# A change to a kernel

A Trainium2 kernel in raw Bass. Each change is traced through the code before it is run; then its result is given, and at the end why.

## The inputs

The reference program's inputs, by name, type and shape:

~~~text
x: float32 [16, 64, 256]
ctx_1024: float32 [16, 1601, 256]
L0_xattn_Wq: float32 [256, 256]
L0_xattn_bq: float32 [256]
L0_xattn_Wk: float32 [256, 256]
L0_xattn_bk: float32 [256]
L0_xattn_Wv: float32 [256, 256]
L0_xattn_bv: float32 [256]
L0_xattn_Wo: float32 [256, 256]
L0_xattn_bo: float32 [256]
L0_xattn_w1: float32 [64, 3]
L0_xattn_b1: float32 [64]
L0_xattn_w2: float32 [64, 64]
L0_xattn_b2: float32 [64]
L0_xattn_w3: float32 [1, 64]
L0_xattn_b3: float32 [1]
L0_attn_ln_g: float32 [256]
L0_attn_ln_b: float32 [256]
L0_attn_mix_w: float32 [256, 1, 3]
L0_attn_mix_b: float32 [256]
L0_attn_Wi: float32 [256, 256]
L0_attn_bi: float32 [256]
L0_attn_Wsin: float32 [256, 64]
L0_attn_bsin: float32 [64]
L0_attn_Wd: float32 [256, 64]
L0_attn_bd: float32 [64]
L0_attn_Wsel: float32 [256, 64]
L0_attn_bsel: float32 [64]
L0_attn_Wso: float32 [64, 256]
L0_attn_bso: float32 [256]
L0_attn_Wg: float32 [256, 256]
L0_attn_bg: float32 [256]
L0_attn_Wout: float32 [256, 256]
L0_attn_bout: float32 [256]
L0_ffn_w_gate: float32 [704, 256]
L0_ffn_w_up: float32 [704, 256]
L0_ffn_w_down: float32 [256, 704]
~~~

## The kernel

This version passes the check below. Parts that the changes do not touch are left out, as marked.

~~~python
from contextlib import ExitStack
import concourse.bass as bass
from concourse import mybir
ALU = mybir.AluOpType
ACT = mybir.ActivationFunctionType
AX = mybir.AxisListType
F32 = mybir.dt.float32
F32R = mybir.dt.float32r
I32 = mybir.dt.int32
P = 128
B = 16
SQ = 64
D = 256
DB = D // P
NTOK = B * SQ
TILES = NTOK // P
H = 16
HD = D // H
SK = 1601
NPAIR = H // 2
PPB = NPAIR // DB
# ... lines 22 to 26 left out
KTILES = (SK + P - 1) // P
KLAST = SK - (KTILES - 1) * P
GW = 4 * P
S1U = NCH * NPAIR
VU = (KTILES + 1) // 2
S2U = VU * PPB
DH = 64
SD = 64
# ... lines 35 to 37 left out
FC = FF // 2
# ... lines 39 to 41 left out
VR = D + D // 2
NKF = 2
LOG_T_MAX = 2.302585092994046
LOG_T_MIN = -LOG_T_MAX
STEPS = S1U
# ... lines 47 to 65 stand in the diff
    COL[_n] = sum(w for _, w in COL.values()), _w
NCOL = sum(w for _, w in COL.values())
NCST = 4
QN = 10
WQ_CALLS = 6
# ... lines 71 to 85 stand in the diff
            "c3g1", "dec", "dec2", "drive", "selh", "zero", "scan", "ss", "gg", "y0", "y1", "zm", "zt", "x2a", "x2",
            "bn4", "ag4", "xn4", "gate0", "up0", "gate1", "up1", "outs"]
TD = {n: i for i, n in enumerate(TD_STEPS)}
TD_N = len(TD_STEPS)
TA_STEPS = ["ht0", "ht1", "xst", "dec", "sel", "u0", "u1", "g0", "g1", "xq", "th0", "th1", "hq0", "hq1"]
TA = {n: i for i, n in enumerate(TA_STEPS)}
TA_N = len(TA_STEPS)
class Slot:
    def __init__(self, it, r, b=None):
        self.it, self.r, self.b = it, r, b
        self.first = 1 if b is None else 0
        self.par = r % 2
        self.tail = b is None or b >= 3
    def lin(self, k, c=0):
        return self.it * (2 * k) + (2 * k * self.first + k * self.r + c)
# ... lines 101 to 112 left out
        return s, (S2_AT.index(at) if at in S2_AT else S2U)
    def td(self, name):
        return self.tile(TD_N, 1 if name is None else TD[name] + 2)
    def ta(self, name):
        return self.tile(TA_N, TA[name] + 1)
    def tl(self, use):
        return self.tile(TL_USES, use + 1)
    def qc(self, call):
        return self.tile(2 * QN, QN * (WQ_CALLS + call + 1))
    def q32(self, off):
        return self.it * 128 + 128 * ((self.r + off) // 2 + 1 + self.first)
    def loads(self, w, off):
        return self.it * (16 * VU) + 16 * (VU * self.first + (VU * (self.r + off) + w) // 2 + 1)
    def context_at(self, step):
        return step in CTX_AT and self.has(*((-1, B - 2) if CTX_AT[step][1] else (0, B - 1)))
    def place(self, w, off):
        return (self.par + off + w) % NKF
# ... lines 130 to 153 stand in the diff
            if ok:
                got.append((step, self.pj(len(got)), what))
        return got
def need(eng, sem, value):
    if isinstance(value, int) and value <= 0:
        return
    eng.wait_ge(sem, value)
def run(eng, slot):
    for b in (-1, 0, 1, 2):
        slot(Slot((b - 1) // 2, 1 + (b - 1) % 2, b))
    with eng.bass.Fori(0, B // 2 - 2, engines=(eng.engine,), hint_back_edge=True) as it:
# ... lines 165 to 168 left out
def build(nc, t, q_dram, out):
    ctx = ExitStack()
    with ctx:
        def sb(name, shape, dt=F32):
            return ctx.enter_context(nc.sbuf_tensor(name, shape, dt))
        def ps(name):
            return ctx.enter_context(nc.psum_tensor(name, [P, 512], F32))
        def sem(name):
            return ctx.enter_context(nc.semaphore(name))
        ident = sb("ident", [P, P])
        blockmask = sb("blockmask", [P, 4])
        cst = sb("cst", [P, NCST])
        cols = sb("cols", [P, NCOL])
        bvs = sb("bvs", [P, DB, DB])
        bvp = sb("bvp", [P, DB])
        hmask = sb("hmask", [P, DB, H])
# ... lines 185 to 191 stand in the diff
        wst = sb("wst", [P, 3, DB, SD])
        wso = sb("wso", [SD, D])
        late = sb("late", [P, 2 * FT * D + DB * FF])
        gate_raw, up_raw = (late[:, FT * D * i:FT * D * (i + 1)].rearrange("p (a b) -> p a b", b=D) for i in range(2))
        qt = late[:, 0:DB * NTOK].rearrange("p (a b) -> p a b", b=NTOK)
        down_raw = late[:, 2 * FT * D:2 * FT * D + DB * FF].rearrange("p (a b) -> p a b", b=FF)
        gate_t, up_t = (sb(n, [P, DB, FF]) for n in ("gate_t", "up_t"))
        down_t = sb("down_t", [P, FT, D])
        stage = sb("stage", [P, NKF, DB, 2 * P])
        cr = sb("cr", [P, NKF, 2, DB, 2 * P], F32R)
        kt = [sb(f"kt{i}", [P, DB, SK + 1]) for i in range(2)]
        vt = [sb(f"vt{i}", [P, KTILES * VR]) for i in range(2)]
# ... lines 204 to 212 left out
        sx = sb("sx", [P, DB, P])
        shrow = sb("shrow", [P, DB, P], F32R)
# ... lines 215 to 219 left out
        w1b = pring[:, 3, 0:3 * DH].rearrange("p (a b) -> p a b", b=DH)
# ... lines 221 to 224 left out
        feat = [sb(f"feat{i}", [P, 3, NPAIR]) for i in range(2)]
# ... lines 226 to 229 left out
        hid = sb("hid", [DH, 2, H])
        lt = sb("lt", [P, 3, H])
# ... lines 232 to 258 left out
        pjp = ps("pjp")
        tlp = ps("tlp")
        consts_in = sem("consts_in")
        late_in = sem("late_in")
        xt_in = sem("xt_in")
        ctx_in = [sem(f"ctx_in{i}") for i in range(NKF)]
        ctx_hi, ctx_lo = sem("ctx_hi"), sem("ctx_lo")
        q_out = sem("q_out")
        q_in = [sem(f"q_in{i}") for i in range(2)]
        q_zero = sem("q_zero")
        ht_zero = sem("ht_zero")
        setup = sem("setup")
        setup_act = sem("setup_act")
        setup_pool = sem("setup_pool")
        setup_pe = sem("setup_pe")
# ... lines 274 to 279 stand in the diff
        vt_ones = sem("vt_ones")
        fin_c = sem("fin_c")
        qc = sem("qc")
        tl_full = sem("tl_full")
        wt_full, wt_out = sem("wt_full"), sem("wt_out")
        td = sem("td")
        tg = sem("tg")
        ta = sem("ta")
        out_done = sem("out_done")
        def col(name, k=0, n=P):
            return cols[0:n, COL[name][0] + k:COL[name][0] + k + 1]
# ... lines 291 to 294 left out
        def _(sp):
# ... lines 296 to 303 left out
            sp.dma_start(w1b[:, :, :], t["w1b"]).then_inc(consts_in, 16)
            sp.dma_start(cst[:, :], t["cst"][:, 0:NCST]).then_inc(consts_in, 16)
# ... lines 306 to 310 left out
            bias = t["cols"].rearrange("(n a i e) m -> i a e n m", n=2, a=2, i=2)
            for q in range(8):
# ... lines 313 to 315 left out
                sp.dma_start(wo[rows_, :, :], order[g, i, a, :, :, :]).then_inc(consts_in, 16)
                sp.dma_start(bvs[rows_, :, :], bias[i, a, :, :, lo:lo + DB]).then_inc(consts_in, 16)
            def load_context(w, place, batch):
                lo = 2 * P * w
                n = min(2 * P, SK - lo)
                sp.dma_start(stage[:, place, :, 0:n], t["ctx"][batch, :, lo:lo + n]
                             .rearrange("a (c p) k -> p (a c) k", p=P)).then_inc(ctx_in[place], 16)
# ... lines 323 to 327 left out
            def load_queries(par, start):
                src = q_dram[:, span(start, SQ)].rearrange("(g r d) n -> r d g n", g=DB, d=HD)
                for r in range(2 * PPB):
                    i = r % 2
                    sp.dma_start(qbd[par][HD * r:HD * r + HD, :, SQ * i:SQ * i + SQ], src[r, :, :, :]
                                 ).then_inc(q_in[par], 16)
            sp.wait_ge(q_zero, 1)
            load_queries(0, 0)
            def slot(s):
# ... lines 337 to 359 left out
                if s.b == 2:
                    sp.wait_ge(wt_out, WT_USES)
# ... lines 362 to 365 left out
        def _(pe):
            pe.wait_ge(consts_in, 16 * NCONST)
            banks = [s1p[0], s1p[1], s1p[2], s2p[0]]
            for k in range(4):
                g, half = k % 2, k // 2
                pe.wait_ge(setup, SETUP_LN + 4 * (half + 1))
                for j in range(4):
                    mm = nc.tensor.transpose(banks[k][:, P * j:P * j + P], xn[:, 4 * half + j, P * g:P * g + P],
                                             ident[:, :])
                mm.then_inc(setup_pe, 1)
            for k in range(4):
                g, half = k % 2, k // 2
                pe.wait_ge(setup_act, 4)
                for d in range(DB):
                    mm = nc.tensor.matmul(banks[k][:, :], wq[:, d, P * g:P * g + P],
                                          xnt[:, d, 512 * half:512 * half + 512], start=(d == 0), stop=(d == DB - 1))
                mm.then_inc(setup_pe, 1)
            pe.wait_ge(setup_act, 8)
# ... lines 384 to 426 stand in the diff
                lo, w = CH[c]
                if u == 0:
                    need(pe, q_in[s.par], s.q32(0))
                if u == (NCH - 1) * NPAIR:
                    need(pe, ks_ready, s.lin(1, 1))
                was, back = before(u)
                need(pe, s1_exp, s.lin(S1U, was + 1 - S1U * back))
                w += c == NCH - 1
                rows = slice(RT * r, RT * r + RT)
                nc.tensor.matmul(s1p[u % 3][:, 0:w], qbd[s.par][rows, g, :], kt[s.par][rows, g, lo:lo + w],
                                 start=True, stop=True).then_inc(s1_full, 1)
            def unit2(v):
                k = 2 * (v // PPB)
                return k, (v + 2) % PPB, [min(P, SK - P * (k + i)) for i in range(min(2, KTILES - k))]
            def scores2(s, units):
                for v in units:
# ... lines 443 to 449 stand in the diff
                                     shrow[rows, :, :].unsqueeze(1).to_broadcast([RT, n, DB, P]),
                                     start=True, stop=False, skip_group_check=True)
                for i in range(len(unit2(units[0])[2])):
                    for g in range(DB):
                        for v in units:
# ... lines 455 to 458 left out
                            mm = nc.tensor.matmul(s2p[v % 2][0:ms[i], at:at + P],
                                                  kt[1 - s.par][rows, g, lo:lo + ms[i]], q2bd[rows, g, :],
                                                  start=False, stop=True, skip_group_check=True)
                            if i == len(ms) - 1 and g == DB - 1:
                                mm.then_inc(s2_full, 1)
            def values(s, v):
                k, r, ms = unit2(v)
                if v == 0:
                    need(pe, vt_ones, 2)
                    need(pe, fin_c, s.lin(FIN_N, FIN_PV - 2 * FIN_N))
                need(pe, s2_exp, s.lin(S2U, v + 1 - S2U))
                for i in range(len(ms)):
                    for g in range(DB):
                        for j in range(2):
                            q = 2 * g + j
                            at = P * (DB * i + g) + SQ * j
                            mm = nc.tensor.matmul(pvp[32 * q:32 * q + 32, SQ * r:SQ * r + SQ],
                                                  vhead(1 - s.par, k + i, ms[i], g, r, j),
                                                  pring[0:ms[i], v % NPR, at:at + SQ],
# ... lines 478 to 484 stand in the diff
                    raw = (gate_raw, up_raw)[use // 3]
                    pe.wait_ge(qc, QN * (2 * (use // 3) + (1 if use % 3 == 0 else 2)))
                    need(pe, wt_out, use)
                    k = use % 3
                    for d in range(DB):
                        for j in range(2):
                            mm = nc.tensor.transpose(tlp[:, 2 * P * d + P * j:2 * P * d + P * j + P],
                                                     raw[:, 2 * k + j, P * d:P * d + P], ident[:, :])
                else:
                    pe.wait_ge(qc, QN * 6)
                    need(pe, wt_out, use)
                    k = use - 6
                    for j in range(2):
                        m = min(P, FF - P * (2 * k + j))
                        for d in range(DB):
                            mm = nc.tensor.transpose(tlp[0:m, D * j + P * d:D * j + P * d + P],
                                                     down_raw[:, d, P * (2 * k + j):P * (2 * k + j) + m], ident[:, :])
                mm.then_inc(wt_full, 1)
            def tail(s, pos):
                def blocks(w, rhs):
                    for g in range(DB):
                        for d in range(DB):
                            last = nc.tensor.matmul(tlp[:, P * g:P * g + P], w[:, d, P * g:P * g + P], rhs[:, d, :],
                                                    start=(d == 0), stop=(d == DB - 1))
                    return last
                if pos == T_AT["wo"]:
# ... lines 511 to 516 stand in the diff
                elif pos == T_AT["h_t"]:
                    need(pe, td, s.td("h0"))
                    for g in range(DB):
                        mm = nc.tensor.transpose(tlp[:, P * g:P * g + P], h0[:, P * g:P * g + P], ident[:, :])
                elif pos == T_AT["state"]:
                    need(pe, td, s.td("c3g1"))
                    need(pe, ta, s.ta("ht1"))
                    for k in range(3):
                        for d in range(DB):
                            mm = nc.tensor.matmul(tlp[0:SD, P * k:P * k + P], wst[:, k, d, :], mixt[:, d, :],
                                                  start=(d == 0), stop=(d == DB - 1))
                elif pos == T_AT["u"]:
                    need(pe, ta, s.ta("sel"))
                    mm = blocks(wi, mixt)
                elif pos == T_AT["g"]:
                    need(pe, ta, s.ta("u1"))
                    mm = blocks(wg2, mixt)
                elif pos == T_AT["y"]:
                    need(pe, ta, s.ta("g1"))
                    need(pe, td, s.td("ss"))
                    for g in range(DB):
                        mm = nc.tensor.matmul(tlp[:, P * g:P * g + P], wso[:, P * g:P * g + P], sdt[:, 5, :],
                                              start=True, stop=True)
                elif pos == T_AT["out"]:
                    need(pe, td, s.td("zt"))
                    for g in range(DB):
                        mm = nc.tensor.matmul(tlp[:, 0:D], zt[:, g, :], wout[:, g, :], start=(g == 0),
# ... lines 544 to 549 stand in the diff
                    c = 0 if pos == T_AT["gate0"] else 1
                    if c == 0:
                        need(pe, ta, s.ta("xq"))
                    else:
                        need(pe, td, s.td("up0"))
                    for d in range(DB):
                        mm = nc.tensor.matmul(tlp[:, 0:FC], xqt[:, d, :], gate_t[:, d, FC * c:FC * c + FC],
                                              start=(d == 0), stop=(d == DB - 1))
                elif pos in (T_AT["up0"], T_AT["up1"]):
                    c = 0 if pos == T_AT["up0"] else 1
                    need(pe, td, s.td(("gate0", "gate1")[c]))
                    for d in range(DB):
                        mm = nc.tensor.matmul(tlp[:, 0:FC], xqt[:, d, :], up_t[:, d, FC * c:FC * c + FC],
                                              start=(d == 0), stop=(d == DB - 1))
                elif pos in (T_AT["h_t0"], T_AT["h_t1"]):
# ... lines 565 to 569 left out
                    for j in range(4 if c == 0 else 2):
                        k = 4 * c + j
                        m = P if k < FT - 1 else FLAST
                        mm = nc.tensor.transpose(tlp[0:m, P * j:P * j + P], hb[:, P * k:P * k + m], ident[:, :])
                elif pos == T_AT["down"]:
                    need(pe, ta, s.ta("hq1"))
                    for k in range(FT):
                        m = P if k < FT - 1 else FLAST
                        mm = nc.tensor.matmul(tlp[:, 0:D], hqt[0:m, k, :], down_t[0:m, k, :], start=(k == 0),
                                              stop=(k == FT - 1))
                else:
                    return
                mm.then_inc(tl_full, 1)
# ... lines 583 to 590 stand in the diff
                            scores(s, step + 1)
# ... lines 592 to 605 stand in the diff
        @block.scalar
        def _(act):
            banks = [s1p[0], s1p[1], s1p[2], s2p[0]]
            for k in range(4):
                g, half = k % 2, k // 2
                act.wait_ge(setup_pe, k + 1)
                nc.scalar.activation(xnt[:, g, 512 * half:512 * half + 512], banks[k][:, :],
                                     ACT.Identity).then_inc(setup_act, 1)
            act.wait_ge(setup, SETUP_HALVES)
            for k in range(4):
                g, half = k % 2, k // 2
                act.wait_ge(setup_pe, 4 + k + 1)
# ... lines 618 to 635 stand in the diff
                    need(act, ks_ready, s.lin(1, 1))
                lo = 2 * P * w
                for g in range(DB):
# ... lines 639 to 644 stand in the diff
                    need(act, pj_full, s.after(("v", VU + w - NKF, 0)) if s.has(0, B) else 0)
                elif ("v", w - NKF, off) in [what for _, _, what in s.plan()]:
                    need(act, pj_full, s.after(("v", w - NKF, off)))
                else:
                    need(act, pj_full, s.prev().after(("v", w - NKF, 1)))
                nc.scalar.activation(cr[:, s.place(w, off), 0, :, :], stage[:, s.place(w, off), :, :],
                                     ACT.Identity).then_inc(ctx_hi, 1)
            def exp1(s, u):
                c, p = u // NPAIR, u % NPAIR
                w = CH[c][1]
                need(act, s1_max, s.lin(S1U, u + 1))
                was, back = before(u)
                need(act, s1_sum, s.lin(S1U, was + 1 - S1U * back))
                nc.scalar.activation(ering[:, u % 3, 0:w], s1p[u % 3][:, 0:w], ACT.Exp,
                                     bias=negm[s.par][:, p, c:c + 1]).then_inc(s1_exp, 1)
# ... lines 660 to 666 left out
            def weights(use):
                act.wait_ge(wt_full, use + 1)
                if use < 6:
                    dst = (gate_t, up_t)[use // 3]
                    lo = 2 * P * (use % 3)
                    w = min(2 * P, FF - lo)
                    nc.scalar.activation(dst[:, :, lo:lo + w],
                                         tlp[:, :].rearrange("p (d n) -> p d n", d=DB)[:, :, 0:w],
                                         ACT.Identity).then_inc(wt_out, 1)
                elif use < 8:
                    k = 2 * (use - 6)
                    nc.scalar.activation(down_t[:, k:k + 2, :].rearrange("p a b -> p (a b)"), tlp[:, :],
                                         ACT.Identity).then_inc(wt_out, 1)
                else:
                    nc.scalar.activation(down_t[:, 4, :], tlp[:, 0:D], ACT.Identity)
                    nc.scalar.activation(down_t[0:FLAST, 5, :], tlp[0:FLAST, D:2 * D],
                                         ACT.Identity).then_inc(wt_out, 1)
            def tail(s, pos):
                if pos == T_AT["h_t"] + 1:
                    need(act, tl_full, s.tl(1))
                    for g in range(DB):
                        nc.scalar.activation(ht[:, g, :, 1:SQ + 1],
                                             tlp[:, P * g:P * g + P].rearrange("p (b n) -> p b n", b=2), ACT.Identity,
                                             bias=col("ln_b", g), scale=col("ln_g", g)).then_inc(ta, 1)
# ... lines 691 to 696 left out
                elif pos == T_AT["u"] + 1:
                    need(act, tl_full, s.tl(3))
                    for g in range(DB):
                        nc.scalar.activation(ut[:, g, :], tlp[:, P * g:P * g + P], ACT.Tanh,
                                             bias=col("bi", g)).then_inc(ta, 1)
                elif pos == T_AT["g"] + 1:
                    need(act, tl_full, s.tl(4))
                    for g in range(DB):
                        nc.scalar.activation(gt[:, g, :], tlp[:, P * g:P * g + P], ACT.Tanh,
                                             bias=halves[:, 2 + g:3 + g], scale=0.5).then_inc(ta, 1)
                elif pos == T_AT["x_t"] + 1:
                    need(act, tl_full, s.tl(7))
                    nc.scalar.activation(xqt[:, :, :].rearrange("p a b -> p (a b)"), tlp[:, 0:D],
                                         ACT.Identity).then_inc(ta, 1)
                elif pos in (T_AT["gate0"] + 1, T_AT["gate1"] + 1):
                    c = 0 if pos == T_AT["gate0"] + 1 else 1
                    need(act, tl_full, s.tl(8 + 2 * c))
                    nc.scalar.activation(th[:, :], tlp[:, 0:FC], ACT.Tanh, scale=0.5).then_inc(ta, 1)
                elif pos == T_AT["h_t0"] + 1:
                    need(act, tl_full, s.tl(12))
                    nc.scalar.activation(hqt[:, 0:4, :].rearrange("p a b -> p (a b)"), tlp[:, :],
                                         ACT.Identity).then_inc(ta, 1)
                elif pos == T_AT["h_t1"] + 1:
                    need(act, tl_full, s.tl(13))
                    nc.scalar.activation(hqt[:, 4, :], tlp[:, 0:P], ACT.Identity)
                    nc.scalar.activation(hqt[0:FLAST, 5, :], tlp[0:FLAST, P:2 * P], ACT.Identity).then_inc(ta, 1)
            def slot(s):
                plan = {step: (use, what) for step, use, what in s.plan()}
                for step in range(STEPS):
                    if s.has(1, B) and step == W_AT:
# ... lines 727 to 733 stand in the diff
                    s_, v = s.second(step, 1)
                    if s_.has(1, B) and v < S2U:
                        exp2(s_, v)
                    s_, u = s.unit(step, 1)
# ... lines 738 to 744 stand in the diff
                        split_context(s, *CTX_AT[step])
                    if s.b in W_SLOT and step - 1 in W_SLOT[s.b]:
                        weights(W_SLOT[s.b][step - 1])
# ... lines 748 to 754 stand in the diff
            nc.gpsimd.memset(powh[:, :], -0.5)
            nc.gpsimd.memset(epst[:, :], EPS).then_inc(setup_pool, 1)
            pool.wait_ge(setup_pool, 1)
            pool.wait_ge(setup, SETUP_MV)
            nc.gpsimd.tensor_tensor(rstd[:, :], mv[:, :, 1], epst[:, :], ALU.add).then_inc(setup_pool, 1)
            pool.wait_ge(setup_pool, 2)
            nc.gpsimd.tensor_tensor(rstd[:, :], rstd[:, :], powh[:, :], ALU.pow).then_inc(setup_pool, 1)
            def slot(s):
                for step in range(STEPS):
                    if s.context_at(step - 1):
                        w, off = CTX_AT[step - 1]
                        need(pool, ctx_hi, s.lin(VU, VU * off + w + 1))
                        c = cr[:, s.place(w, off), :, :, :]
                        nc.gpsimd.tensor_tensor(c[:, 1, :, :], stage[:, s.place(w, off), :, :],
                                                c[:, 0, :, :].bitcast(F32), ALU.subtract).then_inc(ctx_lo, 1)
                    pos = step + STEPS * (s.r - 1)
                    if s.tail and pos in LN_AT:
                        n = LN_AT.index(pos)
                        need(pool, td, s.td(("ag2", "ag3", "ag4")[n]))
                        nc.gpsimd.tensor_tensor(rstd[:, n:n + 1], mv[:, n, 1:2], epst[:, 0:1],
                                                ALU.add).then_inc(tg, 1)
# ... lines 776 to 780 left out
        def _(dve):
            class Chain:
                def __init__(self, sem_, base):
                    self.sem, self.base, self.n = sem_, base, 0
                def __call__(self, ins, wait=True):
                    ins.then_inc(self.sem, 1)
                    self.n += 1
                    if wait:
                        dve.wait_ge(self.sem, self.base + self.n)
            c = Chain(setup, 0)
            nc.vector.memset(idle[:, :], 0.0).then_inc(td, 1)
# ... lines 792 to 813 left out
            for tt in range(TILES):
                c(nc.vector.tensor_scalar(xn[:, tt, :], xs[:, tt, :], mv[:, tt, 0:1], rstd[:, tt:tt + 1], ALU.subtract,
                                          ALU.mult), False)
            for i, w in enumerate((wk, wv)):
                c(nc.vector.tensor_copy(wkv[:, i, 0, :, :], w[:, :, :]))
# ... lines 819 to 827 stand in the diff
                a = qa[:, 0:n].rearrange("p (a b) -> p a b", b=QB)
                m = qm[:, 0:n]
                am, scale, inv = (qs[:, i, 0:nb] for i in range(3))
                def wide(x):
                    return x.unsqueeze(2).to_broadcast([P, nb, QB])
# ... lines 833 to 859 left out
            def weights(call):
                if call == 0:
                    dve.wait_ge(late_in, 16 * NLATE)
                else:
                    dve.wait_ge(qc, QN * call)
                if call < 4:
                    raw = (gate_raw, up_raw)[call // 2]
                    k = 3 * (call % 2)
                    v = raw[:, k:k + 3, :].rearrange("p a b -> p (a b)")
                else:
                    v = down_raw[:, call - 4, :]
                quantize(blocks16(v), v.shape[1] // QB, QN * call)
# ... lines 872 to 883 left out
            def statistics(s, part):
                par = 1 - s.par
# ... lines 886 to 891 left out
                if part == 0:
# ... lines 893 to 901 left out
                    assert c.n == SC_SUMS
                elif part == 1:
                    c = Chain(sc, s.lin(SC_N, SC_SUMS - SC_N))
                    need(dve, w_ready, s.lin(1, 0))
                    need(dve, sc, s.lin(SC_N, SC_SUMS - SC_N))
# ... lines 907 to 909 left out
                    c(nc.vector.tensor_reduce(r8[:, 0, :], es[:, 0, :, :, :], AX.XY, ALU.add), False)
                    c(nc.vector.tensor_tensor(es[:, 1, :, :, :], es[:, 1, :, :, :], twice(st[:, 2, :, :]), ALU.mult))
                    c(nc.vector.tensor_reduce(r8[:, 1, :], es[:, 1, :, :, :], AX.XY, ALU.add), False)
                    c(nc.vector.reciprocal(r8[:, 2, :], r8[:, 0, :]))
# ... lines 914 to 927 stand in the diff
                elif part == 3:
                    c = Chain(sc, s.lin(SC_N, SC_CLIP - SC_N))
                    need(dve, c_ready, s.lin(1, 0))
                    it_ = lt[:, 2, :]
                    c(nc.vector.tensor_tensor(hm[:, :, :], it_.unsqueeze(1).to_broadcast([P, DB, H]),
                                              hmask[:, :, :],
                                              ALU.mult), False)
                    c(nc.vector.tensor_scalar(r8[:, 0, :], lt[:, 2, 0:NPAIR], cst[:, 0:1], None, ALU.mult))
                    c(nc.vector.tensor_reduce(ccol[:, :], hm[:, :, :], AX.X, ALU.add), False)
                    c(nc.vector.scalar_tensor_tensor(out=r8[:, 1, :], in0=lt[:, 2, NPAIR:H], scalar=cst[:, 1:2],
                                                     in1=r8[:, 0, :], op0=ALU.mult, op1=ALU.add))
# ... lines 939 to 946 left out
            def project(s, use, what):
                if what[0] == "v":
                    _, w, off = what
                    need(dve, pj_full, use + 1)
                    n = PPB * min(2, KTILES - 2 * w)
                    m = P if w < VU - 1 else KLAST
                    nc.vector.tensor_copy(
                        vblocks((s.par + off) % 2)[0:m, 4 * PPB * w:4 * PPB * w + 2 * n, :]
                        .rearrange("p (k i) (a e) -> p k i a e", i=2, a=3)[:, :, :, 0::2, :],
                        pjp[0:m, 0:n * 4 * HD].rearrange("p (k a i e) -> p k i a e", a=2, i=2, e=HD)
                        ).then_inc(pj_free, 1)
                elif what[0:2] == ("k", VU - 1):
                    need(dve, pj_free, use + 1)
                    nc.vector.tensor_reduce(kt[(s.par + what[-1]) % 2][:, :, SK], ksum[:, :, :], AX.X,
                                            ALU.add).then_inc(ks_ready, 1)
# ... lines 962 to 982 left out
            def tail(s, pos):
# ... lines 984 to 1009 left out
                elif pos == T_AT["h_t"] + 2:
# ... lines 1011 to 1013 left out
                    for k, tap in enumerate((1, 0, 2)):
                        for g in range(DB):
# ... lines 1016 to 1020 left out
                            else:
                                if g == 0:
                                    dve.wait_ge(td, c.base + c.n)
# ... lines 1024 to 1086 left out
            def slot(s):
# ... lines 1088 to 1091 left out
                for step in range(STEPS):
                    s_, at = s.unit(step, 1)
# ... lines 1094 to 1098 left out
                    s_, u = s.unit(step, 2)
# ... lines 1100 to 1103 left out
                    s_, at = s.unit(step, 2)
# ... lines 1105 to 1113 left out
                if s.b == 2:
                    dve.wait_ge(wt_out, WT_USES)
# ... lines 1116 to 1131 left out
def layout(inputs, np):
    v = {n: np.asarray(a) for n, a in inputs.items()}
    x_, a_ = "L0_xattn_", "L0_attn_"
    def c(a):
        return np.ascontiguousarray(a)
# ... lines 1137 to 1153 left out
    cst = np.concatenate([(p[:, None] // SQ == np.arange(2)), (p[:, None] // HD % 2 == np.arange(2)),
# ... lines 1155 to 1173 left out
~~~

## The check

Each version is built for the chip and then run in the instruction-level simulator with its race detector on. The run must end, and the outputs must be finite and agree with the reference within bounds. A version can fail by a data race, a semaphore race, a deadlock, NaN or inf, wrong values, a read of memory that it has not written, or a refusal by the build. The simulator fills memory that was never written with NaN and refuses most reads of bytes that still belong to an earlier tile.

## Change 1, to the kernel above

~~~diff
--- before.py
+++ after.py
@@ -47,19 +47,19 @@
 HALF = P // 2
 def before(u):
     return (u - 3, 0) if u >= 3 else ((S1U - 3, S1U - 2, S1U - 1)[(u + 1) % 3], 1)
-PJ_PLAN = [(2, ("k", 4, 0)), (4, ("m", 0)), (5.5, ("m", 1)), (7, ("m", 2)), (8, ("v", 4, 0)), (9, ("m", 3)), (10, ("k", 5, 0)),
-           (12, ("v", 5, 0)), (14, ("k", 6, 0)), (15, ("v", 6, 0)), (17, ("k", 0, 1)), (19, ("v", 0, 1)),
-           (21, ("k", 1, 1)), (23, ("v", 1, 1)), (25, ("k", 2, 1)), (27, ("v", 2, 1)), (29, ("k", 3, 1)),
-           (31, ("v", 3, 1))]
-N_M = sum(w[0] == "m" for _, w in PJ_PLAN)
-N_OLD = sum(w[0] != "m" and w[-1] == 0 for _, w in PJ_PLAN)
-N_NEW = len(PJ_PLAN) - N_M - N_OLD
-CTX_AT = {3: (5, 0), 10: (6, 0), 13: (0, 1), 16: (1, 1), 20: (2, 1), 24: (3, 1), 28: (4, 1)}
+PJ_PLAN = [(2, ("k", 4, 0)), (5, ("v", 4, 0)), (7, ("k", 5, 0)), (9, ("v", 5, 0)), (12, ("k", 6, 0)),
+           (14, ("v", 6, 0)), (17, ("k", 0, 1)), (19, ("v", 0, 1)), (21, ("k", 1, 1)), (23, ("v", 1, 1)),
+           (25, ("k", 2, 1)), (27, ("v", 2, 1)), (29, ("k", 3, 1)), (31, ("v", 3, 1))]
+N_OLD = sum(w[-1] == 0 for _, w in PJ_PLAN)
+N_NEW = len(PJ_PLAN) - N_OLD
+CTX_AT = {3: (5, 0), 7: (6, 0), 10: (0, 1), 15: (1, 1), 20: (2, 1), 24: (3, 1), 28: (4, 1)}
 UNTIL = [(lo + w - 1) // (2 * P) for lo, w in CH]
-S2_AT = [12 + v for v in range(S2U)]
-STATS_AT = [1, 3, 7, 8]
-W_AT, C_AT, GELU_AT = 2, 8, 5
-FIN_AT = [11, 12]
+S2_AT = [14 + v for v in range(S2U)]
+STATS_AT = [1, 3, 7, 9]
+MLP_AT = {4: 0, 5: 1, 6: 2, 10: 3}
+N_MLP = len(MLP_AT)
+W_AT, GELU_AT, C_AT, SHIFT_AT = 2, 5, 8, 11
+FIN_AT = [12, 13]
 COL = {}
 for _n, _w in [("bq", 2), ("bk", 2), ("bv", 2), ("b1", 1), ("b2", 1), ("b3", 1), ("ln_g", 2), ("ln_b", 2),
                ("mix_w", 6), ("mix_b", 2), ("bi", 2), ("bsin", 1), ("bd", 1), ("bsel", 1), ("bso", 2), ("bg", 2)]:
@@ -71,15 +71,15 @@
 WT_USES = 9
 TL_USES = 15
 NCONST, NLATE = 11 + 2 + 16, 8
-SC_DIFF, SC_SUMS, SC_VAR, SC_CLIP, SC_N = 2, 5, 14, 15, 21
+SC_DIFF, SC_SUMS, SC_VAR, SC_CLIP, SC_N = 2, 5, 15, 16, 22
 FIN_PV, FIN_N = 4, 8
 SETUP_HALVES = 6
 SETUP_MV = SETUP_LN = SETUP_HALVES + 2 * TILES
 WQ_SLOT = {0: {6: 0, 12: 1, 18: 2, 24: 3}, 1: {10: 4, 16: 5}}
-W_SLOT = {1: {8: 0, 11: 1, 14: 2, 17: 3, 20: 4, 23: 5}, 2: {8: 6, 11: 7, 14: 8}}
-T_AT = {"wo": 13, "h_t": 19, "state": 22, "u": 24, "g": 26, "y": 28, "out": 30, "x_t": 36, "gate0": 38, "up0": 41,
-        "gate1": 43, "up1": 46, "h_t0": 54, "h_t1": 56, "down": 58}
-LN_AT = [15, 17, 32]
+W_SLOT = {1: {12: 0, 14: 1, 16: 2, 18: 3, 21: 4, 24: 5}, 2: {12: 6, 14: 7, 16: 8}}
+T_AT = {"wo": 15, "h_t": 21, "state": 24, "u": 26, "g": 28, "y": 30, "out": 32, "x_t": 41, "gate0": 43, "up0": 46,
+        "gate1": 48, "up1": 51, "h_t0": 58, "h_t1": 60, "down": 62}
+LN_AT = [17, 19, 34]
 QUANT_AT = {LN_AT[2] + 1: (0, range(0, 3)), LN_AT[2] + 2: (0, range(3, 7)), LN_AT[2] + 3: (0, range(7, 10)),
             **{T_AT["up1"] + 2 + i: (1, range(2 * i, 2 * i + 2)) for i in range(5)}}
 TD_STEPS = ["x1a", "x1", "bn2", "ag2", "xin", "bn3", "base", "ag3", "h0", "c1g0", "c1g1", "c2g0", "c2g1", "c3g0",
@@ -130,24 +130,18 @@
     def has(self, lo, hi):
         return self.b is None or lo <= self.b <= hi
     def pj(self, n):
+        full = N_OLD + N_NEW
         if self.b is None:
-            return self.lin(N_M + N_OLD + N_NEW, N_NEW + N_OLD + N_NEW - (N_M + N_OLD + N_NEW) + n)
-        full = N_M + N_OLD + N_NEW
+            return self.lin(full, N_NEW + n)
         if self.b == -1:
             return n
-        if self.b == 0:
-            return N_NEW + n
-        if self.b <= B - 1:
-            return N_NEW + N_OLD + N_NEW + full * (self.b - 1) + n
-        return N_NEW + N_OLD + N_NEW + full * (B - 2) + N_M + N_OLD + n
+        return N_NEW + full * self.b + n
     def after(self, what):
         return next(use + 1 for _, use, w in self.plan() if w == what)
     def plan(self):
         got = []
         for step, what in PJ_PLAN:
-            if what[0] == "m":
-                ok = self.has(1, B)
-            elif what[-1] == 0:
+            if what[-1] == 0:
                 ok = self.has(0, B - 1)
             else:
                 ok = self.has(-1, B - 2)
@@ -185,7 +179,8 @@
         halves = sb("halves", [P, 8])
         wo = sb("wo", [P, DB, D])
         wkv = sb("wkv", [P, 2, 2, DB, D], F32R)
-        w1m = sb("w1m", [P, 3, 2, DH])
+        w1m = sb("w1m", [P, 3, DH])
+        fm = sb("fm", [P, 3, 2, NPAIR])
         w2s = sb("w2s", [DH, P])
         w3b = sb("w3b", [DH, P])
         wi, wg2, wout = (sb(n, [P, DB, D]) for n in ("wi", "wg2", "wout"))
@@ -274,6 +269,7 @@
         s1_full, s1_max, s1_exp, s1_sum = (sem(n) for n in ("s1_full", "s1_max", "s1_exp", "s1_sum"))
         pj_full, pj_free = sem("pj_full"), sem("pj_free")
         ks_ready = sem("ks_ready")
+        mlp_full, mlp_free = sem("mlp_full"), sem("mlp_free")
         sc = sem("sc")
         w_ready, c_ready = (sem(n) for n in ("w_ready", "c_ready"))
         s2_full, s2_exp, pv_done = (sem(n) for n in ("s2_full", "s2_exp", "pv_done"))
@@ -384,43 +380,47 @@
             pe.wait_ge(setup, SETUP_LN + TILES + 4)
             def project(s, use, what):
                 need(pe, pj_free, use)
-                if what[0] == "m":
-                    n = what[1]
-                    if n == 0:
-                        need(pe, sc, s.lin(SC_N, SC_VAR - SC_N))
-                        for i in range(2):
-                            for f in range(3):
-                                mm = nc.tensor.matmul(pjp[0:DH, NPAIR * i:NPAIR * i + NPAIR], w1m[:, f, i, :],
-                                                      feat[1 - s.par][:, f, :], start=(f == 0), stop=(f == 2))
-                    elif n == 1:
-                        mm = nc.tensor.matmul(pjp[:, 0:H], w2s[:, :], hid[:, 0, :], start=True, stop=True)
-                    elif n == 2:
-                        mm = nc.tensor.matmul(pjp[:, 0:H], w3b[:, :], hid[:, 1, :], start=True, stop=True)
-                    else:
-                        need(pe, sc, s.lin(SC_N, 0))
-                        for g in range(DB):
-                            mm = nc.tensor.matmul(pjp[:, P * g:P * g + P], sx[:, g, :], ident[:, :], start=True,
-                                                  stop=True)
+                _, w, off = what
+                need(pe, ctx_lo, s.lin(VU, VU * off + w + 1))
+                parts = [(0, 0, 0), (0, 0, 1), (0, 1, 0), (0, 1, 1), (1, 0, 0), (1, 0, 1)]
+                c = cr[:, s.place(w, off), :, :, :]
+                if what[0] == "k":
+                    n = 2 * P if w < VU - 1 else KLAST + KLAST % 2
+                    for g in range(DB):
+                        for cp, wp, d in parts:
+                            mm = nc.tensor.matmul(pjp[:, 2 * P * g:2 * P * g + n], wkv[:, 0, wp, d, P * g:P * g + P],
+                                                  c[:, cp, d, 0:n], start=(cp + wp + d == 0),
+                                                  stop=((cp, d) == (1, 1)))
                 else:
-                    _, w, off = what
-                    need(pe, ctx_lo, s.lin(VU, VU * off + w + 1))
-                    parts = [(0, 0, 0), (0, 0, 1), (0, 1, 0), (0, 1, 1), (1, 0, 0), (1, 0, 1)]
-                    c = cr[:, s.place(w, off), :, :, :]
-                    if what[0] == "k":
-                        n = 2 * P if w < VU - 1 else KLAST + KLAST % 2
-                        for g in range(DB):
-                            for cp, wp, d in parts:
-                                mm = nc.tensor.matmul(pjp[:, 2 * P * g:2 * P * g + n], wkv[:, 0, wp, d, P * g:P * g + P],
-                                                      c[:, cp, d, 0:n], start=(cp + wp + d == 0),
-                                                      stop=((cp, d) == (1, 1)))
-                    else:
-                        for j in range(min(2, KTILES - 2 * w)):
-                            m = P if 2 * w + j < KTILES - 1 else KLAST
-                            for cp, wp, d in parts:
-                                mm = nc.tensor.matmul(pjp[0:m, D * j:D * j + D], c[:, cp, d, P * j:P * j + m],
-                                                      wkv[:, 1, wp, d, :], start=(cp + wp + d == 0),
-                                                      stop=((cp, d) == (1, 1)))
+                    for j in range(min(2, KTILES - 2 * w)):
+                        m = P if 2 * w + j < KTILES - 1 else KLAST
+                        for cp, wp, d in parts:
+                            mm = nc.tensor.matmul(pjp[0:m, D * j:D * j + D], c[:, cp, d, P * j:P * j + m],
+                                                  wkv[:, 1, wp, d, :], start=(cp + wp + d == 0),
+                                                  stop=((cp, d) == (1, 1)))
                 mm.then_inc(pj_full, 1)
+            def temperature(s, n):
+                need(pe, mlp_free, s.lin(N_MLP, n - N_MLP))
+                if n == 0:
+                    need(pe, sc, s.lin(SC_N, SC_VAR - SC_N))
+                    if s.tail:
+                        need(pe, td, s.td(None if s.r == 1 else "x2a"))
+                    if s.has(3, 3):
+                        pe.wait_ge(wt_out, WT_USES)
+                    if s.b == 2:
+                        pe.wait_ge(wt_out, len(W_SLOT[1]))
+                    for f in range(3):
+                        mm = nc.tensor.matmul(tlp[0:DH, 0:H], w1m[:, f, :], fm[:, f, :, :].rearrange("p i h -> p (i h)"),
+                                              start=(f == 0), stop=(f == 2))
+                elif n == 1:
+                    mm = nc.tensor.matmul(tlp[:, 0:H], w2s[:, :], hid[:, 0, :], start=True, stop=True)
+                elif n == 2:
+                    mm = nc.tensor.matmul(tlp[:, 0:H], w3b[:, :], hid[:, 1, :], start=True, stop=True)
+                else:
+                    need(pe, sc, s.lin(SC_N, 0))
+                    for g in range(DB):
+                        mm = nc.tensor.matmul(tlp[:, P * g:P * g + P], sx[:, g, :], ident[:, :], start=True, stop=True)
+                mm.then_inc(mlp_full, 1)
             def scores(s, u):
                 c, p = u // NPAIR, u % NPAIR
                 g, r = p // PPB, p % PPB
@@ -443,7 +443,7 @@
                     k, r, ms = unit2(v)
                     rows = slice(RT * r, RT * r + RT)
                     if v == 0:
-                        need(pe, pj_free, s.after(("m", 3)))
+                        need(pe, mlp_free, s.lin(N_MLP, 0))
                     need(pe, s2_exp, s.lin(S2U, v - 1 - S2U))
                     n = len(ms)
                     nc.tensor.matmul(s2p[v % 2][0:ms[0], 0:DB * P * n], ones_r[rows, 0:ms[0]],
@@ -478,7 +478,8 @@
                                                   start=(v == 0 and i == 0), stop=(k + i == KTILES - 1),
                                                   skip_group_check=True)
                 mm.then_inc(pv_done, 1)
-            def weights(use):
+            def weights(s, use):
+                pe.wait_ge(mlp_free, s.lin(N_MLP, 0))
                 if use == 0:
                     pe.wait_ge(late_in, 16 * NLATE)
                 if use < 6:
@@ -511,6 +512,8 @@
                     need(pe, fin_c, s.lin(FIN_N, -FIN_N))
                     pe.wait_ge(wt_out, WT_USES)
                     need(pe, td, s.td(None))
+                    if s.has(1, B):
+                        need(pe, mlp_free, s.lin(N_MLP, 0))
                     for g in range(DB):
                         mm = nc.tensor.matmul(tlp[:, 0:D], attnt[:, g, :], wo[:, g, :], start=(g == 0),
                                               stop=(g == DB - 1))
@@ -544,6 +547,8 @@
                                               stop=(g == DB - 1))
                 elif pos == T_AT["x_t"]:
                     need(pe, qc, s.qc(0))
+                    if s.has(1, B):
+                        need(pe, mlp_free, s.lin(N_MLP, 0))
                     for g in range(DB):
                         mm = nc.tensor.transpose(tlp[:, P * g:P * g + P], xn4[:, P * g:P * g + P], ident[:, :])
                 elif pos in (T_AT["gate0"], T_AT["gate1"]):
@@ -583,8 +588,6 @@
             def slot(s):
                 plan = {step: (use, what) for step, use, what in s.plan()}
                 for step in range(STEPS):
-                    if step - 0.5 in plan:
-                        project(s, *plan[step - 0.5])
                     if step % 2 == 0:
                         if s.has(0, B - 1):
                             scores(s, step)
@@ -592,14 +595,18 @@
                         s_, v = s.second(step, 0)
                         if s_.has(1, B) and v < S2U:
                             scores2(s_, (v, v + 1))
+                        if step in MLP_AT and s.has(1, B):
+                            temperature(s, MLP_AT[step])
                         s_, v = s.second(step, 2)
                         if s_.has(1, B) and v < S2U:
                             values(s_, v)
                             values(s_, v + 1)
                     if step in plan:
                         project(s, *plan[step])
+                    if step % 2 == 1 and step in MLP_AT and s.has(1, B):
+                        temperature(s, MLP_AT[step])
                     if s.b in W_SLOT and step in W_SLOT[s.b]:
-                        weights(W_SLOT[s.b][step])
+                        weights(s, W_SLOT[s.b][step])
                     if s.tail:
                         tail(s, step + STEPS * (s.r - 1))
             run(pe, slot)
@@ -618,18 +625,9 @@
                 nc.scalar.activation(qt[:, g, 512 * half:512 * half + 512], banks[k][:, :], ACT.Identity,
                                      bias=halves[:, 4 + g:5 + g], scale=0.25).then_inc(setup_act, 1)
             def project(s, use, what):
-                if what[0] == "v" or what == ("m", 2):
+                if what[0] == "v":
                     return
                 need(act, pj_full, use + 1)
-                if what == ("m", 3):
-                    nc.scalar.activation(shrow[:, :, :].rearrange("p a b -> p (a b)"), pjp[:, 0:DB * P],
-                                         ACT.Identity).then_inc(pj_free, 1)
-                    return
-                if what[0] == "m":
-                    n = what[1]
-                    nc.scalar.activation(hid[:, n, :], pjp[0:DH, 0:H], ACT.Gelu,
-                                         bias=col("b1" if n == 0 else "b2", 0, DH)).then_inc(pj_free, 1)
-                    return
                 _, w, off = what
                 m = 2 * P if w < VU - 1 else KLAST
                 if w == 0:
@@ -639,6 +637,10 @@
                     mm = nc.scalar.activation(kt[(s.par + off) % 2][:, g, lo:lo + m], pjp[:, 2 * P * g:2 * P * g + m],
                                               ACT.Identity, bias=col("bk", g), accum_out=ksum[:, g, w:w + 1])
                 mm.then_inc(pj_free, 1)
+            def gelu(s, n):
+                need(act, mlp_full, s.lin(N_MLP, n + 1 - N_MLP))
+                nc.scalar.activation(hid[:, n, :], tlp[0:DH, 0:H], ACT.Gelu,
+                                     bias=col("b1" if n == 0 else "b2", 0, DH)).then_inc(mlp_free, 1)
             def split_context(s, w, off):
                 need(act, ctx_in[s.place(w, off)], s.loads(w, off))
                 if w < NKF:
@@ -727,7 +729,7 @@
                         need(act, sc, s.lin(SC_N, SC_DIFF - SC_N))
                         nc.scalar.activation(st[:, 1, :, :], st[:, 0, :, :], ACT.Exp).then_inc(w_ready, 1)
                     if s.has(1, B) and step == GELU_AT + 1:
-                        project(s, *plan[GELU_AT + 0.5])
+                        gelu(s, 1)
                     if s.has(1, B) and step == C_AT:
                         need(act, sc, s.lin(SC_N, SC_CLIP - SC_N))
                         nc.scalar.activation(lt[:, 2, :], lt[:, 1, :], ACT.Exp, scale=-1.0).then_inc(c_ready, 1)
@@ -738,7 +740,7 @@
                     if s_.has(0, B - 1):
                         exp1(s_, u)
                     s_, at = s.unit(step, 1)
-                    uses = {step_: (use, what) for step_, use, what in s_.plan() if what[0] == "k" or what == ("m", 3)}
+                    uses = {step_: (use, what) for step_, use, what in s_.plan() if what[0] == "k"}
                     if at in uses:
                         project(s_, *uses[at])
                     if s.context_at(step):
@@ -748,7 +750,11 @@
                     if s.tail:
                         tail(s, step + STEPS * (s.r - 1))
                     if s.has(1, B) and step == GELU_AT:
-                        project(s, *plan[GELU_AT - 1])
+                        gelu(s, 0)
+                    if s.has(1, B) and step == SHIFT_AT:
+                        need(act, mlp_full, s.lin(N_MLP, 0))
+                        nc.scalar.activation(shrow[:, :, :].rearrange("p a b -> p (a b)"), tlp[:, 0:DB * P],
+                                             ACT.Identity).then_inc(mlp_free, 1)
             run(act, slot)
         @block.gpsimd
         def _(pool):
@@ -819,9 +825,7 @@
                 c(nc.vector.tensor_tensor(wkv[:, i, 1, :, :], w[:, :, :], wkv[:, i, 0, :, :].bitcast(F32),
                                           ALU.subtract), False)
             for f, k in enumerate((1.0 / (SQ * SK), -1.0 / SQ, 1.0 / SQ)):
-                for i in range(2):
-                    c(nc.vector.tensor_scalar(w1m[:, f, i, :], w1b[:, f, :], cst[:, i:i + 1], k, ALU.mult, ALU.mult),
-                      False)
+                c(nc.vector.tensor_scalar(w1m[:, f, :], w1b[:, f, :], k, None, ALU.mult), False)
             dve.wait_ge(setup, c.n)
             def quantize(v, nb, idx, ops=range(QN)):
                 n = nb * QB
@@ -914,14 +918,16 @@
                     c(nc.vector.tensor_tensor(r8[:, 3, :], r8[:, 2, :], r8[:, 2, :], ALU.mult))
                     c(nc.vector.tensor_tensor(r8[:, 4, :], r8[:, 1, :], r8[:, 3, :], ALU.mult))
                     c(nc.vector.tensor_scalar(f[:, 2, :], r8[:, 4, :], 1.0 / (SK - 1), -1.0 / (SK * (SK - 1)),
-                                              ALU.mult, ALU.add), False)
+                                              ALU.mult, ALU.add))
+                    c(nc.vector.tensor_tensor(fm[:, :, :, :], f[:, :, :].unsqueeze(2).to_broadcast([P, 3, 2, NPAIR]),
+                                              cst[:, 0:2].unsqueeze(1).unsqueeze(3).to_broadcast([P, 3, 2, NPAIR]),
+                                              ALU.mult), False)
                     assert SC_SUMS + c.n == SC_VAR
                 elif part == 2:
-                    use = s.after(("m", 2)) - 1
-                    need(dve, pj_full, use + 1)
-                    nc.vector.tensor_scalar(lt[:, 0, :], pjp[:, 0:H], col("b3"), LOG_T_MAX, ALU.add,
-                                            ALU.min).then_inc(pj_free, 1)
-                    need(dve, pj_free, use + 1)
+                    need(dve, mlp_full, s.lin(N_MLP, 3 - N_MLP))
+                    nc.vector.tensor_scalar(lt[:, 0, :], tlp[:, 0:H], col("b3"), LOG_T_MAX, ALU.add,
+                                            ALU.min).then_inc(mlp_free, 1)
+                    need(dve, mlp_free, s.lin(N_MLP, 3 - N_MLP))
                     c = Chain(sc, s.lin(SC_N, SC_VAR - SC_N))
                     c(nc.vector.tensor_scalar(lt[:, 1, :], lt[:, 0, :], LOG_T_MIN, None, ALU.max), False)
                     assert SC_VAR + c.n == SC_CLIP
~~~

### Trace

1. Hunks in order.
- Schedule constants: the "m" entries leave `PJ_PLAN` (14 uses, `N_OLD` 6, `N_NEW` 8). `CTX_AT`, `S2_AT`, `STATS_AT`, `FIN_AT`, `W_SLOT`, `T_AT` and `LN_AT` move. `MLP_AT = {4: 0, 5: 1, 6: 2, 10: 3}` and `SHIFT_AT = 11` are new. `SC_VAR`, `SC_CLIP` and `SC_N` rise by one.
- `pj` and `plan`: the use numbering of bank `pjp`.
- SBUF: `w1m` becomes `[P, 3, DH]`, and `fm` `[P, 3, 2, NPAIR]` is added.
- Semaphores `mlp_full` and `mlp_free` are added.
- PE: the four MLP uses move from `pjp` to bank `tlp` in `temperature`. New waits stand in `scores2`, `weights`, and in `tail` at "wo" and "x_t".
- ACT: `gelu` and the `shrow` copy read `tlp`.
- DVE: setup of `w1m`, the product into `fm`, and `lt` read from `tlp`.

2. Size of a slot. `STEPS = S1U = NCH * NPAIR` and `NPAIR` is 8; `NCH` is left out. A bank holds 512 fp32 columns and 1602 columns are needed, so `NCH` is at least 4. `before(0)` gives S1U-2, which must use bank 0 of three: 30 % 3 = 0 for S1U 32, while 38 % 3 = 2 for 40. So `STEPS` is 32.

3. Numbering of `pj`. For b=-1 the uses are 0..7; b=0 has 8 + 0 = 8 to 21; b=1 starts at 22. In the loop b=3 gives lin(14, 8+n) = 42 + 8 + n, which equals 8 + 14*3 + n. The numbers are continuous, and b=16 has no projections.

4. `cr` slots. `(6,0)` at step 7 overwrites the place of w=4 and waits for `after(("v", 4, 0))`, issued at PE step 5. `(0,1)` at 10 has place (par+1)%2, that of w=5, and waits for `("v", 5, 0)` at step 9. `(1,1)` at 15 waits for `("v", 6, 0)` at step 14. Each producer is at an earlier step.

5. Counting `mlp_free`. Each slot with `has(1, B)` gives four increments: `gelu(0)`, `gelu(1)`, the DVE write of `lt[:, 0, :]`, and the `shrow` activation. Slots -1 and 0 give none. For b=1, lin(4, n-4) = 4 + n - 4 = n, so use n waits for n earlier frees. For b=2 it is 4 + n. In the loop at it=0, r=1 (b=3), it is 8 + 4 + n - 4 = 8 + n. Therefore lin(4, 0) is 4b: every free of the current slot, the fourth included.

6. Operands of the first MLP. `w1m` is made from `w1b` by a one-scalar `tensor_scalar`, with `dve.wait_ge(setup, c.n)` behind it. `fm` is the product of `f` and `cst[:, 0:2]`, both SBUF and broadcast with step 0. Is `f[:, 2, :]` complete when it is read? Its `False` was dropped, so the chain waits first. The Trainium skill says a same-engine read after write needs that semaphore. PE reads `fm` after `sc` reaches lin(SC_N, SC_VAR - SC_N), 15 for b=1; the assert ties that number to the chain. The next overwrite of `fm` comes after DVE part 2 waited for `mlp_full` use 3 of the previous slot, and matmuls complete in program order.

7. Slot b=1 by hand. PE step 4: `temperature(s, 0)` writes `tlp[0:64, 0:16]`. ACT at the end of step 5 reads it and frees 1. PE step 5: use 1 waits for 1. ACT at the start of step 6 frees 2. PE step 6: use 2; DVE at step 7 frees 3. PE step 10: use 3 waits for 3 and for `sc` = 22. ACT step 11 frees 4. `weights` at step 12 waits for 4 and `scores2` at 14 waits for 4, both behind the producing PE instruction. This slot runs through.

8. Is `tlp` safe between slots 1, 2 and 3? At b=2, use 0 has `pe.wait_ge(wt_out, len(W_SLOT[1]))`, 6, which covers every weight read of slot 1. Weights of b=2 begin at step 12 after `mlp_free` 8. At b=3 the wait for `wt_out` 9 covers them. No reader and writer of the bank are left unordered here.

9. `shrow` overwrite at ACT step 11. The previous batch's second scores reach position 41, with the last pair issued at PE step 8. ACT waits for `mlp_full` 4b, posted by use 3 at PE step 10, later than those matmuls. The Trainium skill's tensor-engine page says matmuls complete in program order, so the old readers are finished.

10. Tail waits in an r=1 slot. "wo" is at position 15, step 15. For b=3 it needs `mlp_free` 12, and use 3 was issued at step 10. The order is satisfiable.

11. Tail waits in an r=2 slot. `tail(s, step + STEPS * (s.r - 1))` puts `T_AT["x_t"]` = 41 at step 41 - 32 = 9. Its new lines are `if s.has(1, B): need(pe, mlp_free, s.lin(N_MLP, 0))`. Which use gives the last free? `MLP_AT` issues use 3 at step 10, one step after. Take the first such slot, b=4 (it=0, r=2, first=1): the wait value is 0 + 8 + 4*2 + 0 = 16. Frees available at step 9: 12 from slots 1 to 3, then three in this slot, 15 in all. The sixteenth comes only from
`need(act, mlp_full, s.lin(N_MLP, 0))`, which needs `mlp_full` 16, posted by `temperature(s, 3)` on the PE.

12. Could that use be issued ahead of the wait? In the PE `slot`, step 9 runs `temperature` only if `step in MLP_AT`, and 9 is absent; then `tail(s, 41)` blocks. Step 10 is reached only afterwards in the same stream. The queue only pulls weight loads ahead, so the matmuls of use 3 do not pass the wait. No other line increments `mlp_full` or `mlp_free`. Were STEPS 40, position 41 would be step 1, still before step 10. The Fori body is left out, but `run` also has to reach even batches; for any of them that has this tail and `has(1, B)` the value is 4b against 4b - 1.

13. Remaining place: use 0 in r=2 waits for `td` "x2a", the stage following "out" at position 32, so the bank is handed over before step 4. Slots b=1 and b=2 have no tail, so the stall is first met at b=4.

14. Weighing. Numbering, operands and bank hand-overs of slots 1 to 3 close. The PE wait at "x_t" asks for a free that depends on a PE instruction one step later; this is certain on every schedule. Forecast: PE stops at step 9 of batch 4, ACT waits for `mlp_full` 16, and the remaining engines stall behind them, so the run deadlocks before any value can be compared.

Verdict before the run: it deadlocks (chance of passing: 3 in 100).

### Result

The version deadlocked.

~~~text
DeadlockException: Deadlock detected!
simulate(): machine quiescent with 13 timeline(s) still parked — deadlock:
  Core 0: PE waits for ACT, ACT waits for PE.
  The program has branches, so an instruction said to be still to come may never run.
  Core 0: PE is stuck at I-3304 (Matmult, kernel.py:553): mlp_free (Sem124) is 15 and must be >= 16. ACT I-5894 (Activation, kernel.py:642) adds 1 on each pass of its loop, and ACT is stuck in that loop at I-6397; 15 more instructions would add to it.
  Core 0: ACT is stuck at I-6397 (Activation, kernel.py:711): tl_full (Sem134) is 7 and must be >= 8. PE I-2486 (Matmult, kernel.py:518) adds 1 on each pass of its loop, and PE is stuck in that loop at I-3304; 44 more instructions would add to it.
  Core 0: SP is stuck at I-9456 (FusedRegOps, just before kernel.py:317): ctx_lo (Sem
~~~

## Trying a fix

Steps 11 and 12 found this: PE's line shows `mlp_free` 15 against 16 at "x_t". ACT's shows `tl_full` 7 against 8; the SP line is cut. "x_t" needs only 4b-1. Use 3 must then await "xq", and "gate0" must await free 4b, preserving both `tlp` hand-overs.

~~~diff
--- before.py
+++ after.py
@@ -419,4 +419,6 @@
                 else:
                     need(pe, sc, s.lin(SC_N, 0))
+                    if s.tail and s.r == 2:
+                        need(pe, ta, s.ta("xq"))
                     for g in range(DB):
                         mm = nc.tensor.matmul(tlp[:, P * g:P * g + P], sx[:, g, :], ident[:, :], start=True, stop=True)
@@ -549,5 +551,5 @@
                     need(pe, qc, s.qc(0))
                     if s.has(1, B):
-                        need(pe, mlp_free, s.lin(N_MLP, 0))
+                        need(pe, mlp_free, s.lin(N_MLP, -1))
                     for g in range(DB):
                         mm = nc.tensor.transpose(tlp[:, P * g:P * g + P], xn4[:, P * g:P * g + P], ident[:, :])
@@ -556,4 +558,6 @@
                     if c == 0:
                         need(pe, ta, s.ta("xq"))
+                        if s.has(1, B):
+                            need(pe, mlp_free, s.lin(N_MLP, 0))
                     else:
                         need(pe, td, s.td("up0"))
~~~

At b=4, three frees admit "x_t" at step 9; ACT copies `xqt` at step 10, admitting use 3. The `shrow` copy at step 11 precedes ACT's gate read at step 12, so "gate0" can wait for free 16. The same order holds for b=16, while b=18 has no MLP. The new waits point to earlier or independently ready work. The remaining risk is a hidden schedule or `tlp` fault in left-out lines, which seems small beside the closed cycle. Chance of passing: 86 in 100.

The patched version passed the check.

The pass confirms that the closed cycle is gone and that the two added waits and the lowered one can all be met in the simulated run; the patched version was not run on a chip. The patch cures the fault and keeps all four uses on `tlp`. Use 3 now follows ACT's copy into `xqt`, and "gate0" follows the `shrow` copy, as the shared bank requires. No hunk was tested alone, so the need for each rests on the code.

## Why change 1 failed

The deciding rule comes from the code: a wait must not need a result that follows it in its own stream. The skill pages give each engine one in-order stream, with only weight loads pulled ahead, so a chip would hang too (not run). Before change 1 the whole MLP ran in `pjp`, ordered by `pj_free`, and "x_t" had no wait on it.

The trace in hindsight. Steps 11 and 12 decided it, and they hold. Step 14 is false in "ACT waits for `mlp_full` 16": ACT is stuck earlier, in the tail of step 10, before `SHIFT_AT`. Step 6 is false in "DVE part 2 waited for `mlp_full` use 3": the wait is `s.lin(N_MLP, 3 - N_MLP)`, the third count, posted by use 2; its ordering conclusion stands. Step 2 rested on the left-out `NCH`; it tested only 32 and 40, and 56 would also fit its modulo test. The printed steps up to 31 favour 32, and the result at "x_t" agrees. The trace stopped at the stall and did not ask what orders use 3 behind ACT's read of the "x_t" result, or "gate0" behind the `shrow` copy; the patched version supplies both.

To carry over. When work moves to a shared bank and a consumer gets a wait for all of a slot's frees, fold each tail position to its step in the slot and check that every counted use which the waiting engine itself issues stands before the wait in its stream, in each slot parity. Where a use falls between two tail steps, check the hand-over of the bank on both sides of it.
